# A change to a kernel

A Trainium2 kernel in raw Bass. Each change is traced through the code before it is run; then its result is given, and at the end why.

## The inputs

From the reference program:

~~~python
kernel_name = 'mk_conv_seq_d1_conv_nchw512_364b45'
_drawn_inputs = setup_inputs
def setup_inputs(seed: int = 0):
    np.random.seed(seed)
    _w = jnp.asarray
    def _rec_inputs():
        import jax
        import jax.numpy as jnp
        _gk = jax.random.key(seed)
        x = 7.22e-05 + 1 * jax.random.normal(jax.random.fold_in(_gk, 1), (16, 512, 32, 32), jnp.float32)
        return x
    x = _rec_inputs()
    def _L0_conv_setup():
        import jax, jax.numpy as jnp
        import numpy as np
        NUM_GROUPS = 32
        EPS = 1e-06
        def group_norm(x, gamma, beta):
            B, C, H, W = x.shape
            xg = x.reshape(B, NUM_GROUPS, C // NUM_GROUPS, H, W)
            mean = jnp.mean(xg, axis=(2, 3, 4), keepdims=True)
            var = jnp.var(xg, axis=(2, 3, 4), keepdims=True)
            xn = ((xg - mean) * jax.lax.rsqrt(var + EPS)).reshape(B, C, H, W)
            return xn * gamma[None, :, None, None] + beta[None, :, None, None]
        def conv1x1(x, w, b):
            return jnp.einsum('oc,bchw->bohw', w, x) + b[None, :, None, None]
        key = jax.random.key(seed)
        ks = jax.random.split(key, 10)
        B, C, H, W = (16, 512, 32, 32)
        s = 1.0 / np.sqrt(C)
        inp = {'hidden_states': jax.random.normal(ks[0], (B, C, H, W), dtype=jnp.float32), 'norm_gamma': jnp.ones((C,), dtype=jnp.float32), 'norm_beta': jnp.zeros((C,), dtype=jnp.float32), 'wq': jax.random.normal(ks[1], (C, C), dtype=jnp.float32) * s, 'bq': jnp.zeros((C,), dtype=jnp.float32), 'wk': jax.random.normal(ks[2], (C, C), dtype=jnp.float32) * s, 'bk': jnp.zeros((C,), dtype=jnp.float32), 'wv': jax.random.normal(ks[3], (C, C), dtype=jnp.float32) * s, 'bv': jnp.zeros((C,), dtype=jnp.float32), 'wo': jax.random.normal(ks[4], (C, C), dtype=jnp.float32) * s, 'bo': jnp.zeros((C,), dtype=jnp.float32)}
        return inp
    _L0_conv_all = _L0_conv_setup()
    _L0_conv_in = {k: v for k, v in _L0_conv_all.items() if k in ('norm_gamma', 'norm_beta', 'wq', 'bq', 'wk', 'bk', 'wv', 'bv', 'wo', 'bo', )}
    del _L0_conv_all
    return {
        "x": x,
        "L0_conv_norm_gamma": _L0_conv_in["norm_gamma"],
        "L0_conv_norm_beta": _L0_conv_in["norm_beta"],
        "L0_conv_wq": _L0_conv_in["wq"],
        "L0_conv_bq": _L0_conv_in["bq"],
        "L0_conv_wk": _L0_conv_in["wk"],
        "L0_conv_bk": _L0_conv_in["bk"],
        "L0_conv_wv": _L0_conv_in["wv"],
        "L0_conv_bv": _L0_conv_in["bv"],
        "L0_conv_wo": _L0_conv_in["wo"],
        "L0_conv_bo": _L0_conv_in["bo"],
    }
def setup_inputs(seed=0):
    import zlib
    import numpy as np
    out = dict(_drawn_inputs(seed))
    spreads = {'L0_conv_norm_gamma': (1.0, 0.2),
     'L0_conv_norm_beta': (0.0, 0.1),
     'L0_conv_bq': (0.0, 0.8),
     'L0_conv_bk': (0.0, 0.8),
     'L0_conv_bv': (0.0, 0.1),
     'L0_conv_bo': (0.0, 0.1)}
    factors = {}
    for name, (base, spread) in spreads.items():
        noise = np.random.default_rng([zlib.crc32(name.encode()), seed]).standard_normal(out[name].shape)
        drawn = base * np.exp(spread * noise) if base else spread * noise
        out[name] = jnp.asarray(drawn.astype(out[name].dtype))
    for name, factor in factors.items():
        out[name] = (out[name] * factor).astype(out[name].dtype)
    return out
~~~

## The kernel

This version passes the check below. Parts that the changes do not touch are left out, as marked.

~~~python
from contextlib import ExitStack
import concourse.bass as bass
from concourse import mybir
F32 = mybir.dt.float32
F32R = mybir.dt.float32r
ALU = mybir.AluOpType
ACT = mybir.ActivationFunctionType
MAX_ALL = bass.bass_isa.ReduceOp.max
ADD_ALL = bass.bass_isa.ReduceOp.add
AX = mybir.AxisListType
P = 128
GROUPS = 32
# ... lines 13 to 16 left out
T_ORDER = (4, 5, 2, 7, 6, 1, 3)
T_AT = {p: n + 1 for n, p in enumerate(T_ORDER)}
W_ORDER = (2, 1, 3, 4, 5, 7, 6)
# ... lines 20 to 27 left out
    (p, q) for pair in ((0, 1), (2, 3)) for p in (1, 6, 5, 3, 2, 4) for q in pair)
# ... lines 29 to 48 left out
def attention_program(nc, x, gamma, beta, wq, bq, wk, wv, bv, wo, bo, out):
    B, C, H, W = x.shape
    N = H * W
    KC = C // P
    NJ = N // P
    HALF = N // 2
    QUARTER = C // 2
    CG = C // GROUPS
    SCALE = float(C) ** -0.5
    PIECES = N * KC // HALF
    BLOCK = 32
    assert HALF == 512 and C == 512 and NJ == 2 * KC and P % CG == 0 and B >= 2
    x_d = x.rearrange("b (k p) h w -> b p k (h w)", p=P)
    out_d = out.rearrange("b (k p) h w -> b k p (h w)", p=P)
    w_d = {n: a.rearrange("(k p) n -> p k n", p=P) for n, a in (("q", wq), ("k", wk), ("v", wv), ("o", wo))}
# ... lines 64 to 67 left out
    with ExitStack() as ctx:
        def sb(name, shape, dt=F32):
            return ctx.enter_context(nc.sbuf_tensor(name, [P, *shape], dt))
        def sem(name):
            return ctx.enter_context(nc.semaphore(name))
        w_split = sb("w_split", [2, TW], F32R)
        wt_hi, wt_lo = (w_split[:, n, :].rearrange("p (b k n) -> p b k n", b=7, k=2) for n in range(2))
# ... lines 75 to 78 left out
        scores = sb("scores", [2 * NJ, HALF])
        room = sb("room", [8, HALF])
        red, wide = sb("red", [2, HALF]), sb("wide", [2, HALF])
        ident = sb("ident", [P])
        bq_s, vecs = sb("bq_s", [KC]), sb("vecs", [3, KC])
        gamma_s, beta_s, bo_s = (vecs[:, n, :] for n in range(3))
        t_bias, out_bias, wo_bv, t_step = sb("t_bias", [KC]), sb("out_bias", [KC]), sb("wo_bv", [KC]), sb("t_step", [2])
# ... lines 86 to 95 left out
        a21 = full[:, 0:2, HALF:N]
        for n, b_ in enumerate((S1, S3, S2, S4)):
            blocks[b_] = scores[:, 2 * n:2 * n + 2, :]
        first_blocks = {**blocks, S4: red[:]}
        snap_t = {"a": 6, "b": 7, "y": 14}
        sum_t = [{"D3": 8, "D1": 9, "D2": 10, "B11": 11, "B22": 12, "B21": 13},
                 {"D3": 5, "D1": 4, "D2": 0, "B11": 1, "B22": 2, "B21": 3}]
        snap_first = {"a": room[:, 1, :], "b": room[:, 3, :], "y": room[:, 5, :]}
        def t_snap(first, r, name):
            return snap_first[name] if first and r else scores[:, snap_t[name], :]
        def t_sum(first, r, name):
            return scores[:, 15 if first and r and name == "D3" else sum_t[r][name], :]
# ... lines 108 to 113 stand in the diff
        wvs_hi, wvs_lo, wot_hi, wot_lo = big_hi[:, 0:4, :], big_lo[:, 0:4, :], big_hi[:, 4:8, :], big_lo[:, 4:8, :]
# ... lines 115 to 122 stand in the diff
        bias_terms = [a[:, n, :] for a in (red, wide) for n in range(2)]
        b12_copy = red[:, 0, :].rearrange("p (k n) -> p k n", k=2)
        def low(a):
            return a[:, :, 0:QUARTER]
# ... lines 127 to 130 left out
        wv_from = {1: low(wov[0]), 2: low(wov[1]), 3: high(wov[1]), 4: wov_d[3], 5: wov_d[0], 6: wov_d[1], 7: wov_d[2]}
# ... lines 132 to 137 left out
        def v_snap(n, r):
            return room[:, 2 * n + r, :].rearrange("p (q n) -> p q n", q=2)
        v_sums = {"C11": 0, "C21": 1, "C22": 2}
        def v_block(a, x, r):
            rows = slice((KC if x in ("C21", "C22") else 0) + 2 * r, (KC if x in ("C21", "C22") else 0) + 2 * r + 2)
# ... lines 143 to 149 stand in the diff
        wq_in = [sem(f"wq_in{o}") for o in range(KC)]
        x0_in = [sem(f"x0_in{k}") for k in range(KC)]
        piece_in = [sem(f"piece_in{n}") for n in range(6)]
        full_in = [sem(f"full_in{k}") for k in range(KC)]
        kept_t_out, kept_v_out, wt_in, wvs_in = (sem(n) for n in ("kept_t_out", "kept_v_out", "wt_in", "wvs_in"))
        rest_in = sem("rest_in")
        out_stored = [sem(f"out_stored{n}") for n in range(8)]
        consts_set, max_all, sum_all, rstd_set, wv_split, reduce_begun = (
            sem(n) for n in ("consts_set", "max_all", "sum_all", "rstd_set", "wv_split", "reduce_begun"))
        primed = sem("primed")
        wkq_summed, wov_summed, wo_turned, bias_summed = (
            sem(n) for n in ("wkq_summed", "wov_summed", "wo_turned", "bias_summed"))
        t_summed, s_summed, v_summed, o_summed, p_used = (
            sem(n) for n in ("t_summed", "s_summed", "v_summed", "o_summed", "p_used"))
        wk_high, wq_high, wv_high, wot_high, b12_copied, wov_copied, wt_high, wvs_high = (
            sem(n) for n in ("wk_high", "wq_high", "wv_high", "wot_high", "b12_copied", "wov_copied", "wt_high",
                             "wvs_high"))
        h_full, h_high, t_snapped, t_high, s_snapped, c12_copied, v_high, exp_set, p_high = (
            sem(n) for n in ("h_full", "h_high", "t_snapped", "t_high", "s_snapped", "c12_copied", "v_high", "exp_set",
                             "p_high"))
        wk_split, wq_split, wot_split, wd_set, wdv_set, wt_split, wvs_split = (
            sem(n) for n in ("wk_split", "wq_split", "wot_split", "wd_set", "wdv_set", "wt_split", "wvs_split"))
        t_bias_set, biases_set, bv_used = sem("t_bias_set"), sem("biases_set"), sem("bv_used")
        terms_set, bias_step, filler_set = sem("terms_set"), sem("bias_step"), sem("filler_set")
        h_summed, h_split, t_added, t_split, s_added, v_split, p_split = (
            sem(n) for n in ("h_summed", "h_split", "t_added", "t_split", "s_added", "v_split", "p_split"))
        max_step, centred, sum_step, inv_set = (sem(n) for n in ("max_step", "centred", "sum_step", "inv_set"))
        zeros_set, bn_set, chan_set, group_step, var_set, scale_step = (
# ... lines 178 to 183 stand in the diff
                image(b, True)
            image(B - 1, False)
        def count(b, per_image, step):
            return b * per_image + step
        def t_count(b, first, per_row, r, step):
            return 2 * (step - 1) + r + 1 if first else count(b, 2 * per_row, per_row * r + step)
        MAX_STEPS, SUM_STEPS = 7, 6
        @block.sync
        def _(sp):
            for o in range(KC):
                sp.dma_start(wk_raw[:, o, :], w_d["k"][:, o, :]).then_inc(wk_in[o], 16)
                sp.dma_start(wq_raw[:, o, :], w_d["q"][:, o, :]).then_inc(wq_in[o], 16)
            for k in (2, 3, 0, 1):
                sp.dma_start(full[:, k, :], x_d[0][:, k, :]).then_inc(x0_in[k], 16)
            for o in range(KC):
# ... lines 199 to 204 stand in the diff
                sp.dma_start(out_d[b], x_d[b].rearrange("p k n -> k p n")).then_inc(rest_in, 16)
                def piece(n):
                    k, half = divmod(n, 2)
                    sp.dma_start(pieces[n % 6],
                                 x_d[b + 1][:, k, half * HALF:(half + 1) * HALF]).then_inc(piece_in[n % 6], 16)
                if more and not first:
                    sp.wait_ge(h_split, count(b, 7, 7))
                    for n in range(2):
                        piece(n)
                    sp.wait_ge(o_scaled, count(b, 8, 8))
                    for n in range(2, 6):
                        piece(n)
                if first:
# ... lines 218 to 226 stand in the diff
                if more:
                    for n in range(6, PIECES):
                        sp.wait_ge(bn_set, count(b, PIECES, PIECES + n - 5))
                        piece(n)
                    if first:
                        sp.dma_start(kept_v, w_split[:].bitcast(F32)).then_inc(kept_v_out, 16)
                    sp.wait_ge(bn_set, count(b, PIECES, 2 * PIECES))
                    for k, x in ((3, None), (2, "C22"), (1, "C21"), (0, "C11")):
                        if x:
                            sp.wait_ge(v_split, count(b, 8, VL_AT[x, 1]))
                        sp.dma_start(full[:, k, :], x_d[b + 1][:, k, :]).then_inc(full_in[k], 16)
                    sp.wait_ge(v_summed, count(b, 28, 28))
# ... lines 239 to 250 stand in the diff
            nc.gpsimd.memset(minus_half[:], -0.5).then_inc(consts_set, 1)
            nc.gpsimd.memset(primer[:], 1.0).then_inc(consts_set, 1)
            pool.wait_ge(consts_set, 3)
            nc.gpsimd.affine_select(out=ident[:], in_=ident[:], compare_op=ALU.not_equal, fill=1.0, base=0,
                                    pattern=[[-1, P]], channel_multiplier=1).then_inc(consts_set, 1)
            def low_wv(o):
                pool.wait_ge(wv_high, o + 1)
                nc.gpsimd.tensor_tensor(wvs_lo[:, o, :], wv_raw[:, o, :], wvs_hi[:, o, :].bitcast(F32),
                                        ALU.subtract).then_inc(wv_split, 1)
# ... lines 260 to 262 left out
            def prime():
                nc.gpsimd.partition_all_reduce(primer[:, 1:2], primer[:, 0:1], P, MAX_ALL).then_inc(primed, 1)
            pool.wait_ge(terms_set, KC)
            nc.gpsimd.tensor_tensor(wide[:], wide[:], red[:], ALU.add).then_inc(bias_step, 1)
            pool.wait_ge(bias_step, 1)
            nc.gpsimd.tensor_tensor(wide[:, 0, :], wide[:, 0, :], wide[:, 1, :], ALU.add).then_inc(bias_step, 1)
            deviation(0)
            pool.wait_ge(vec_in, 16 * len(vec_d))
            pool.wait_ge(rstd_set, 1)
            nc.gpsimd.tensor_tensor(h_scale[:], gamma_s, rstd[:], ALU.mult).then_inc(scale_step, 1)
            pool.wait_ge(scale_step, 1)
            nc.gpsimd.tensor_tensor(mean_scaled[:], chan_g_kv[:, :, 0], h_scale[:], ALU.mult).then_inc(scale_step, 1)
            pool.wait_ge(scale_step, 2)
            nc.gpsimd.tensor_tensor(h_shift[:], beta_s, mean_scaled[:], ALU.subtract).then_inc(scale_step, 1)
# ... lines 277 to 279 left out
            def image(b, more):
                for half in range(2):
                    pool.wait_ge(max_step, count(b, MAX_STEPS, MAX_STEPS))
                    pool.sem_inc(reduce_begun, 1)
                    nc.gpsimd.partition_all_reduce(wide[:, half, :], red[:, half, :], P, MAX_ALL).then_inc(max_all, 1)
                if more:
# ... lines 286 to 289 left out
                for half in range(2):
                    pool.wait_ge(centred, count(b, 8, 4 * half + 4))
                    pool.wait_ge(sum_step, count(b, SUM_STEPS, 3 * half + 3))
# ... lines 293 to 299 stand in the diff
                                   accum_op=ALU.add).then_inc(out_stored[n], 16)
            images(pool, image)
        @block.tensor
        def _(pe):
# ... lines 304 to 307 left out
            def cols(n):
                return slice(n * P, (n + 1) * P)
# ... lines 310 to 335 left out
            for o in range(KC):
                pe.wait_ge(wot_split, KC if o == 0 else o + 1)
                pe.wait_ge(wv_split, o + 1)
# ... lines 339 to 492 left out
        def _(act):
# ... lines 494 to 502 left out
            def normalise(b, k):
                act.wait_ge(scale_step, count(b, 3, 3))
                nc.scalar.activation(full[:, k, :], full[:, k, :], ACT.Identity, bias=h_shift[:, k:k + 1],
                                     scale=h_scale[:, k:k + 1]).then_inc(h_full, 1)
# ... lines 507 to 513 left out
            def high_wt(p):
# ... lines 515 to 518 left out
                nc.scalar.activation(wt_hi[:, p - 1, :, :], wt_from[p], ACT.Identity,
                                     scale=-1.0 if p == 2 else 1.0).then_inc(wt_high, 1)
            act.wait_ge(bq_in, 16)
            for o in range(KC):
                nc.scalar.activation(bias_terms[o], wk_raw[:, o, :], ACT.Identity,
                                     scale=bq_s[:, o:o + 1]).then_inc(terms_set, 1)
# ... lines 525 to 548 left out
            def high_wv(n):
                p = W_ORDER[n]
                if n == 0:
                    act.wait_ge(t_summed, 14)
                    act.wait_ge(kept_t_out, 16)
                    act.wait_ge(wov_copied, KC)
                if p in (4, 5, 6, 7):
                    act.wait_ge(wdv_set, {5: 1, 6: 2, 7: 3, 4: 4}[p])
                nc.scalar.copy(wt_hi[:, p - 1, :, :], wv_from[p]).then_inc(wvs_high, 1)
            def snap(b, r, n, name, at, first=False):
                act.wait_ge(t_summed, t_count(b, first, 7, r, at))
                if r == 1 and not first:
                    act.wait_ge(t_added, count(b, 12, C_AT[{"a": "D3", "b": "D2", "y": "D1"}[name]]))
                elif r == 1:
                    act.wait_ge(h_summed, 2)
                    act.wait_ge(h_split, 1)
                nc.scalar.copy(t_snap(first, r, name), bank[alpha_t[r]][:]).then_inc(t_snapped, 1)
            def high_t(b, r, name, first=False):
                p = PRODUCT_OF[name]
                if name == "D4":
                    act.wait_ge(t_summed, t_count(b, first, 7, r, T_AT[3]))
                    nc.scalar.copy(t_hi[:, OF_T[p], r, :], bank[alpha_t[r]][:]).then_inc(t_high, 1)
                else:
                    act.wait_ge(t_added, t_count(b, first, 6, r, C_AT[name]))
                    nc.scalar.copy(t_hi[:, OF_T[p], r, :], t_sum(first, r, name)).then_inc(t_high, 1)
# ... lines 574 to 585 left out
            def exponentials(b, half, n):
                j = half * NJ + 2 * G_PAIRS[n]
                act.wait_ge(centred, count(b, 8, half * 4 + n + 1))
                nc.scalar.activation(scores[:, j:j + 2, :], scores[:, j:j + 2, :], ACT.Exp,
                                     scale=SCALE).then_inc(exp_set, 1)
            def high_p(b, half, n):
# ... lines 592 to 597 left out
                nc.scalar.copy(p_hi[:, j, :], scores[:, half * NJ + j, :]).then_inc(p_high, 1)
            def bias_output(b, n, last=False):
                c = n % KC
                act.wait_ge(o_scaled, count(b, 8, (0 if last else 8) + n + 1))
                nc.scalar.activation(scaled(n), scaled(n), ACT.Identity,
                                     bias=out_bias[:, c:c + 1]).then_inc(o_done, 1)
            def first_parts():
# ... lines 605 to 615 left out
                for r in range(2):
                    high_t(0, r, "D3", True)
                high_h(0, 6, True)
                for r in range(2):
                    snap(0, r, 2, "y", T_AT[6], True)
                copy_wov(2)
                copy_wov(3)
                for name in G_ORDER[1:]:
                    for r in range(2):
                        high_t(0, r, name, True)
            def later_parts(b):
                act.wait_ge(h_split, count(b, 7, 7))
# ... lines 628 to 641 stand in the diff
                    high_t(b, r, "B11")
                    if r == 0:
                        snap(b, 1, 0, "a", T_AT[4])
                    high_t(b, r, "B22")
                    high_t(b, r, "B21")
            def image(b, more, first=False):
# ... lines 648 to 652 left out
                if first:
                    for n in range(3):
                        high_wv(n)
                for pair in range(2):
                    for n, p in enumerate((1, 6, 5)):
                        for q in (2 * pair, 2 * pair + 1):
                            act.wait_ge(s_summed, count(b, 28, S_AT[p, q]))
# ... lines 660 to 673 stand in the diff
                snap_v(b, 1, 1)
                exponentials(b, 0, 0)
                snap_v(b, 2, 0)
# ... lines 677 to 702 left out
                for n in range(NJ):
                    high_p(b, 1, n)
                    if more and n == 2:
                        next_full(0)
                    if more and 3 <= n < 6:
                        act.wait_ge(v_summed, count(b, 28, 28))
                        high_h(b + 1, n - 3)
                if more:
                    for n in range(3, 7):
                        high_h(b + 1, n)
                if first:
                    act.wait_ge(biases_set, 2)
# ... lines 715 to 721 stand in the diff
                image(b, True)
            image(B - 1, False)
        @block.vector
        def _(dve):
            def bn_piece(n, piece):
                nc.vector.bn_stats(bn[:, n, :], piece).then_inc(bn_set, 1)
            def next_piece(b, n):
                if n < 2 or n >= 6:
                    dve.wait_ge(piece_in[n % 6], count(b, 32, 16 * (n // 6 + 1)))
                else:
                    dve.wait_ge(piece_in[n], count(b, 16, 16))
                bn_piece(n, pieces[n % 6])
# ... lines 734 to 737 left out
            def group_average(b, at, out, of):
                nc.vector.transpose(turned[:], of).then_inc(group_step, 1)
                dve.wait_ge(group_step, count(b, 10, at + 1))
                nc.vector.tensor_reduce(sums[:], turned[:].rearrange("p (g d) -> p g d", d=CG), AX.X,
                                        ALU.add).then_inc(group_step, 1)
                dve.wait_ge(group_step, count(b, 10, at + 2))
                nc.vector.tensor_scalar(averages[:].rearrange("p (g d) -> p g d", d=CG),
                                        sums[:].unsqueeze(2).to_broadcast([P, BLOCK // CG, CG]), 1.0 / CG, None,
                                        ALU.mult).then_inc(group_step, 1)
                dve.wait_ge(group_step, count(b, 10, at + 3))
                nc.vector.transpose(out, averages[:]).then_inc(group_step, 1)
            def group_variance(b):
# ... lines 750 to 752 left out
                nc.vector.tensor_tensor(diff[:], chan_kv[:, :, 0], chan_g_kv[:, :, 0],
                                        ALU.subtract).then_inc(group_step, 1)
                dve.wait_ge(group_step, count(b, 10, 5))
                nc.vector.tensor_tensor(square[:, 0:KC], diff[:], diff[:], ALU.mult).then_inc(group_step, 1)
# ... lines 757 to 759 left out
                nc.vector.scalar_tensor_tensor(var_g[:], square_g[:, 0:KC], EPS, chan_g_kv[:, :, 1], ALU.add,
                                               ALU.add).then_inc(var_set, 1)
            def affine(b):
                dve.wait_ge(rstd_set, count(b, 1, 1))
                nc.vector.tensor_tensor(h_scale[:], gamma_s, rstd[:], ALU.mult).then_inc(scale_step, 1)
                dve.wait_ge(scale_step, count(b, 3, 1))
                nc.vector.tensor_tensor(mean_scaled[:], chan_g_kv[:, :, 0], h_scale[:],
                                        ALU.mult).then_inc(scale_step, 1)
                dve.wait_ge(scale_step, count(b, 3, 2))
                nc.vector.tensor_tensor(h_shift[:], beta_s, mean_scaled[:], ALU.subtract).then_inc(scale_step, 1)
            def sum_h(b, n, first=False):
                blocks_ = first_blocks if first else blocks
                if n == 0:
                    dve.wait_ge(h_full, count(b, KC, KC))
                    nc.vector.tensor_tensor(blocks[S1], a21, blocks[A22], ALU.add).then_inc(h_summed, 1)
                elif n == 1:
                    nc.vector.tensor_tensor(blocks[S3], blocks[A11], a21, ALU.subtract).then_inc(h_summed, 1)
                elif n == 2:
                    dve.wait_ge(h_summed, count(b, 4, 1))
                    nc.vector.tensor_tensor(blocks[S2], blocks[S1], blocks[A11], ALU.subtract).then_inc(h_summed, 1)
                else:
                    dve.wait_ge(h_summed, count(b, 4, 3))
                    nc.vector.tensor_tensor(blocks_[S4], blocks[A12], blocks[S2], ALU.subtract).then_inc(h_summed, 1)
            def low_h(b, n, first=False):
                a = (H_FIRST if first else H_ORDER)[n]
                dve.wait_ge(h_high, H_FIRST_HIGH_AT[a] if first else count(b, 7, n + 1))
                if a not in (A11, A12, A22):
                    dve.wait_ge(h_summed, count(b, 4, {S1: 1, S3: 2, S2: 3, S4: 4}[a]))
                nc.vector.tensor_tensor(h_lo[:, a, :, :], (first_blocks if first else blocks)[a], h_hi[:, a, :, :].bitcast(F32),
                                        ALU.subtract).then_inc(h_split, 1)
# ... lines 790 to 792 left out
            for o in range(KC):
                dve.wait_ge(wk_high, o + 1)
                nc.vector.tensor_tensor(wk_lo[:, o, :], wk_raw[:, o, :], wk_hi[:, o, :].bitcast(F32),
                                        ALU.subtract).then_inc(wk_split, 1)
                dve.wait_ge(wq_high, o + 1)
                nc.vector.tensor_tensor(wq_lo[:, o, :], wq_raw[:, o, :], wq_hi[:, o, :].bitcast(F32),
                                        ALU.subtract).then_inc(wq_split, 1)
# ... lines 800 to 803 left out
            dve.wait_ge(bn_set, PIECES)
            channel_stats(0)
            group_variance(0)
            for o in range(KC):
                dve.wait_ge(wot_high, o + 1)
                nc.vector.tensor_tensor(wot_lo[:, o, :], bank[KC + o], wot_hi[:, o, :].bitcast(F32),
                                        ALU.subtract).then_inc(wot_split, 1)
# ... lines 811 to 813 left out
            nc.vector.tensor_tensor(d1, b12_copy, b11, ALU.subtract).then_inc(wd_set, 1)
            dve.wait_ge(wd_set, 1)
            nc.vector.tensor_tensor(d2, b22, d1, ALU.subtract).then_inc(wd_set, 1)
            nc.vector.tensor_tensor(d3, b22, b12_copy, ALU.subtract).then_inc(wd_set, 1)
            dve.wait_ge(wd_set, 3)
            nc.vector.tensor_tensor(neg_d4, b21, d2, ALU.subtract).then_inc(wd_set, 1)
            dve.wait_ge(t_bias_set, 1)
            nc.vector.tensor_tensor(t_step[:], t_bias[:, 2:4], t_bias[:, 0:2], ALU.subtract).then_inc(biases_set, 1)
            for p in W_ORDER:
                dve.wait_ge(wt_high, max(W_AT[p], 3))
                if p == 2:
                    nc.vector.scalar_tensor_tensor(wt_lo[:, p - 1, :, :], wt_from[p], -1.0,
                                                   wt_hi[:, p - 1, :, :].bitcast(F32), ALU.mult,
                                                   ALU.subtract).then_inc(wt_split, 1)
                else:
                    nc.vector.tensor_tensor(wt_lo[:, p - 1, :, :], wt_from[p], wt_hi[:, p - 1, :, :].bitcast(F32),
                                            ALU.subtract).then_inc(wt_split, 1)
            low_h(0, 0, True)
            dve.wait_ge(wt_split, 7)
            dve.wait_ge(bias_summed, 1)
            dve.wait_ge(biases_set, 1)
# ... lines 835 to 844 stand in the diff
                    dve.wait_ge(t_added, t_count(b, first, 6, r, C_AT[other]))
                    return t_sum(first, r, other)
                if name == "D3":
                    dve.wait_ge(t_summed, t_count(b, first, 7, r, T_AT[5]))
                    dve.wait_ge(t_snapped, t_count(b, first, 3, r, 1))
                    op = nc.vector.scalar_tensor_tensor(o, bank[eps_t[r]][:], t_step[:, r:r + 1],
                                                        t_snap(first, r, "a"), ALU.add, ALU.subtract)
                elif name == "D1":
                    dve.wait_ge(t_summed, t_count(b, first, 7, r, T_AT[7]))
                    dve.wait_ge(t_snapped, t_count(b, first, 3, r, 3))
                    op = nc.vector.tensor_tensor(o, bank[beta_t[r]][:], t_snap(first, r, "y"), ALU.add)
                elif name == "D2":
                    dve.wait_ge(t_summed, t_count(b, first, 7, r, T_AT[1]))
                    dve.wait_ge(t_snapped, t_count(b, first, 3, r, 2))
                    op = nc.vector.scalar_tensor_tensor(o, bank[eps_t[r]][:], t_bias[:, 2 + r:3 + r],
                                                        t_snap(first, r, "b"), ALU.add, ALU.subtract)
                elif name == "B11":
                    op = nc.vector.tensor_tensor(o, made("D2"), t_sum(first, r, "D3"), ALU.subtract)
                elif name == "B22":
                    op = nc.vector.tensor_tensor(o, made("D2"), t_sum(first, r, "D1"), ALU.add)
                else:
                    dve.wait_ge(t_high, t_count(b, first, 7, r, G_AT[4]))
                    op = nc.vector.tensor_tensor(o, bank[alpha_t[r]][:], t_sum(first, r, "D2"), ALU.add)
                op.then_inc(t_added, 1)
            def low_t(b, r, name, first=False):
                p = PRODUCT_OF[name]
                dve.wait_ge(t_high, t_count(b, first, 7, r, G_AT[p]))
# ... lines 872 to 884 stand in the diff
                for name in C_ORDER[1:]:
                    for r in range(2):
                        add_t(0, r, name, True)
# ... lines 888 to 907 stand in the diff
                low_t(b, 0, "B22")
# ... lines 909 to 917 stand in the diff
                low_t(b, 1, "D2")
                low_t(b, 1, "D1")
                low_t(b, 1, "B22")
                low_t(b, 1, "B21")
            def add_s(b, name, q):
# ... lines 923 to 932 left out
                nc.vector.tensor_tensor(scores[:, o, :], bank[at][:], snap_s(q, n), ALU.add).then_inc(s_added, 1)
            halves = scores[:].rearrange("p (s j) n -> p s j n", s=2)
            def maximum(b, step, j):
                if step:
                    dve.wait_ge(max_step, count(b, MAX_STEPS, step))
                before = halves[:, :, 0, :] if step == 0 else red[:]
                nc.vector.tensor_tensor(red[:], before, halves[:, :, j, :], ALU.max).then_inc(max_step, 1)
            def centre(b, half, n):
                dve.wait_ge(max_all, count(b, 2, half + 1))
                j = half * NJ + 2 * G_PAIRS[n]
                nc.vector.tensor_tensor(scores[:, j:j + 2, :], scores[:, j:j + 2, :],
                                        wide[:, half, :].unsqueeze(1).to_broadcast([P, 2, HALF]),
                                        ALU.subtract).then_inc(centred, 1)
            def low_p(b, half, n):
                j = J_ORDER[n]
                dve.wait_ge(p_high, count(b, 16, half * NJ + n + 1))
                nc.vector.tensor_tensor(p_lo[:, j, :], scores[:, half * NJ + j, :], p_hi[:, j, :].bitcast(F32),
                                        ALU.subtract).then_inc(p_split, 1)
            def add_v(b, x, r):
# ... lines 952 to 954 left out
                nc.vector.tensor_tensor(o, v_pair(gamma_v[r]), o, ALU.add).then_inc(v_added, 1)
            def low_v(b, x, r):
# ... lines 957 to 962 left out
                nc.vector.tensor_tensor(v_block(v_lo, x, r), of, v_block(v_hi, x, r).bitcast(F32),
                                        ALU.subtract).then_inc(v_split, 1)
            def add_up(b, half):
# ... lines 966 to 968 left out
                nc.vector.tensor_tensor(e[:, 0:4, :], e[:, 0:4, :], e[:, 4:8, :], ALU.add).then_inc(sum_step, 1)
                dve.wait_ge(sum_step, at + 1)
                nc.vector.tensor_tensor(e[:, 0:2, :], e[:, 0:2, :], e[:, 2:4, :], ALU.add).then_inc(sum_step, 1)
                dve.wait_ge(sum_step, at + 2)
                nc.vector.tensor_tensor(red[:, half, :], e[:, 0, :], e[:, 1, :], ALU.add).then_inc(sum_step, 1)
            def inverse(b, half):
# ... lines 975 to 981 left out
                nc.vector.transpose(wide[:, half, :].rearrange("p (n s) -> p n s", s=BLOCK),
                                    column[:].unsqueeze(2).to_broadcast([P, HALF // BLOCK, BLOCK])).then_inc(inv_set, 1)
            def output(b, n):
                half, c = divmod(n, KC)
# ... lines 986 to 1000 stand in the diff
                nc.vector.tensor_tensor(wov_d[2], v22, v12, ALU.subtract).then_inc(wdv_set, 1)
# ... lines 1002 to 1021 stand in the diff
                    first_weights()
                else:
                    make_t(b)
                step = 0
                for pair in range(2):
                    q0, q1 = 2 * pair, 2 * pair + 1
                    if more and pair == 0 and not first:
                        for n in range(6):
                            next_piece(b, n)
                    if more and pair == 1 and not first:
                        dve.wait_ge(bn_set, count(b + 1, PIECES, PIECES))
# ... lines 1033 to 1040 stand in the diff
                    if first and pair == 1:
                        dve.wait_ge(bn_set, count(b + 1, PIECES, PIECES))
                    if more and pair == 1:
                        channel_stats(b + 1)
                        group_variance(b + 1)
                    add_s(b, "C11", q0)
# ... lines 1047 to 1063 stand in the diff
                add_v(b, "C22", 0)
                centre(b, 0, 3)
                add_v(b, "C22", 1)
                low_v(b, "C12", 0)
# ... lines 1068 to 1093 left out
                if more:
                    for n in range(3):
                        low_h(b + 1, n)
                    dve.wait_ge(sum_step, count(b, SUM_STEPS, 3))
                    for n in range(4):
                        sum_h(b + 1, n)
# ... lines 1100 to 1102 left out
                for n in range(KC):
                    output(b, n)
                if more:
                    for n in range(3, 7):
# ... lines 1107 to 1114 stand in the diff
            image(B - 1, False)
_TAKEN = {"x": "x", "L0_conv_norm_gamma": "gamma", "L0_conv_norm_beta": "beta", "L0_conv_wq": "wq",
          "L0_conv_bq": "bq", "L0_conv_wk": "wk", "L0_conv_wv": "wv", "L0_conv_bv": "bv",
          "L0_conv_wo": "wo", "L0_conv_bo": "bo"}
# ... lines 1119 to 1133 left out
~~~

## The check

Each version is built for the chip and then run in the instruction-level simulator with its race detector on. The run must end, and the outputs must be finite and agree with the reference within bounds. A version can fail by a data race, a semaphore race, a deadlock, NaN or inf, wrong values, a read of memory that it has not written, or a refusal by the build. The simulator fills memory that was never written with NaN and refuses most reads of bytes that still belong to an earlier tile.

## Change 1, to the kernel above

~~~diff
--- before.py
+++ after.py
@@ -108,6 +108,7 @@
         pieces = [a[:, n, :] for a, n in ((room, 6), (room, 7), (red, 0), (red, 1), (wide, 0), (wide, 1))]
         def scaled(n):
             return scores[:, (NJ + n) if n < KC else n - KC, :]
+        rest = room[:, 7, :]
         def snap_s(q, n):
             return room[:, 3 * (q % 2) + n, :]
         wq_raw, wk_raw, wo_raw, wv_raw = (scores[:, n * KC:(n + 1) * KC, :] for n in range(4))
@@ -115,8 +116,7 @@
         wq_hi, wq_lo, wk_hi, wk_lo = big_hi[:, 8:12, :], big_lo[:, 8:12, :], big_hi[:, 12:16, :], big_lo[:, 12:16, :]
         wov = (wide[:], room[:, 6:8, :])
         wov_d = [scores[:, n, :].rearrange("p (k n) -> p k n", k=2) for n in (10, 11, 14, 15)]
-        wo_again = [scores[:, n, :] for n in (2, 3, 10, 11)]
-        bv_rows, wo_bv_terms = scores[:, 6, :], scores[:, 7, :]
+        bv_rows, wo_bv_terms = scores[:, 13, :], scores[:, 12, :]
         psum = ctx.enter_context(nc.psum_tensor("psum", [P, 8, 512], F32))
         bank = [psum[:, n, :] for n in range(8)]
         wkq, wd_t = psum[:, 0:4, :], scores[:, 0:4, :]
@@ -143,7 +143,7 @@
             return a[:, rows, slice(QUARTER, C) if x in ("C12", "C22") else slice(0, QUARTER)]
         def o_bank(n):
             return bank[n]
-        bq_in, vec_in, bv_in, wo_back = sem("bq_in"), sem("vec_in"), sem("bv_in"), sem("wo_back")
+        bq_in, vec_in, bv_in = sem("bq_in"), sem("vec_in"), sem("bv_in")
         wo_in = [sem(f"wo_in{o}") for o in range(KC)]
         wv_in = [sem(f"wv_in{o}") for o in range(KC)]
         wk_in = [sem(f"wk_in{o}") for o in range(KC)]
@@ -178,6 +178,7 @@
             sem(n) for n in ("zeros_set", "bn_set", "chan_set", "group_step", "var_set", "scale_step"))
         v_snapped, v_added = sem("v_snapped"), sem("v_added")
         turn_step, o_scaled, o_done = sem("turn_step"), sem("o_scaled"), sem("o_done")
+        rest_held, last_added, last_stored = sem("rest_held"), sem("last_added"), sem("last_stored")
         block = ctx.enter_context(nc.Block())
         def images(engine, image):
             with engine.Fori(0, B - 1) as b:
@@ -199,6 +200,8 @@
                 sp.dma_start(wo_raw[:, o, :], w_d["o"][:, o, :]).then_inc(wo_in[o], 16)
             for o in range(KC):
                 sp.dma_start(wv_raw[:, o, :], w_d["v"][:, o, :]).then_inc(wv_in[o], 16)
+            sp.wait_ge(wv_split, KC)
+            sp.dma_start(bv_rows, bv.partition_broadcast(P)).then_inc(bv_in, 16)
             sp.wait_ge(wt_split, 7)
             sp.dma_start(kept_t, w_split[:].bitcast(F32)).then_inc(kept_t_out, 16)
             def image(b, more, first=False):
@@ -218,9 +221,6 @@
                     sp.wait_ge(wvs_split, 7)
                     for n in range(6):
                         piece(n)
-                    for c in range(KC):
-                        sp.dma_start(wo_again[c], w_d["o"][:, c, :]).then_inc(wo_back, 16)
-                    sp.dma_start(bv_rows, bv.partition_broadcast(P)).then_inc(bv_in, 16)
                 else:
                     sp.wait_ge(t_summed, count(b, 14, 14))
                     sp.dma_start(w_split[:].bitcast(F32), kept_v).then_inc(wvs_in, 16)
@@ -239,12 +239,19 @@
                     if first:
                         sp.wait_ge(kept_v_out, 16)
                     sp.dma_start(w_split[:].bitcast(F32), kept_t).then_inc(wt_in, 16)
+                else:
+                    sp.wait_ge(h_split, count(b, 7, 7))
+                    sp.dma_start(rest, x_d[b][:, KC - 1, HALF:N]).then_inc(rest_held, 16)
+                    sp.wait_ge(rest_in, count(b, 16, 16))
+                    sp.wait_ge(last_added, 1)
+                    sp.dma_start(out_d[b, KC - 1, :, HALF:N], scaled(2 * KC - 1)).then_inc(last_stored, 16)
             image(0, True, True)
             with sp.Fori(1, B - 1) as b:
                 image(b, True)
             image(B - 1, False)
             for n in range(2 * KC):
-                sp.wait_ge(out_stored[n], 16 * B)
+                sp.wait_ge(out_stored[n], 16 * (B if n < 2 * KC - 1 else B - 1))
+            sp.wait_ge(last_stored, 16)
         @block.gpsimd
         def _(pool):
             nc.gpsimd.memset(ident[:], 0.0).then_inc(consts_set, 1)
@@ -293,7 +300,7 @@
                     pool.sem_inc(reduce_begun, 1)
                     nc.gpsimd.partition_all_reduce(wide[:, half, :], red[:, half, :], P, ADD_ALL).then_inc(sum_all, 1)
                 pool.wait_ge(rest_in, count(b, 16, 16))
-                for n in range(2 * KC):
+                for n in range(2 * KC if more else 2 * KC - 1):
                     half, c = divmod(n, KC)
                     pool.wait_ge(o_done, count(b, 8, n + 1))
                     pool.dma_start(out_d[b, c, :, half * HALF:(half + 1) * HALF], scaled(n),
@@ -628,14 +635,14 @@
                 for r in range(2):
                     if r == 0:
                         snap(b, r, 0, "a", T_AT[4])
-                        for n in (KC, KC + 1):
+                    snap(b, r, 1, "b", T_AT[2])
+                    high_t(b, r, "D3")
+                    if r == 0:
+                        for n in range(KC, 2 * KC - 1):
                             bias_output(b, n, last=True)
-                    snap(b, r, 1, "b", T_AT[2])
+                    snap(b, r, 2, "y", T_AT[6])
                     if r == 0:
-                        for n in (KC + 2, KC + 3):
-                            bias_output(b, n, last=True)
-                    high_t(b, r, "D3")
-                    snap(b, r, 2, "y", T_AT[6])
+                        bias_output(b, 2 * KC - 1, last=True)
                     high_t(b, r, "D1")
                     high_t(b, r, "D2")
                     high_t(b, r, "D4")
@@ -660,14 +667,13 @@
                             if pair == 1:
                                 act.wait_ge(s_added, count(b, 12, ADD_AT[("C11", "C21", "C22")[n], q - 2]))
                             nc.scalar.copy(snap_s(q, n), bank[alpha_s[q % 2]][:]).then_inc(s_snapped, 1)
-                            if first and pair == 0 and n < 2:
-                                high_wv(3 + 2 * n + q)
                     for q in (2 * pair, 2 * pair + 1):
                         act.wait_ge(s_summed, count(b, 28, S_AT[3, q]))
                         act.wait_ge(t_split, count(b, 14, 14))
-                        if first and pair == 1:
-                            act.wait_ge(bv_used, KC)
                         nc.scalar.copy(scores[:, NJ + q, :], bank[alpha_s[q % 2]][:]).then_inc(c12_copied, 1)
+                    if first and pair == 0:
+                        for n in range(3, 7):
+                            high_wv(n)
                 snap_v(b, 0, 0)
                 snap_v(b, 0, 1)
                 snap_v(b, 1, 0)
@@ -715,7 +721,7 @@
                 for n in range(KC):
                     bias_output(b, n)
                 if not more:
-                    for n in range(KC, 2 * KC):
+                    for n in range(KC, 2 * KC - 1):
                         bias_output(b, n)
             image(0, True, True)
             with act.Fori(1, B - 1) as b:
@@ -835,10 +841,6 @@
             dve.sem_inc(o_scaled, 8)
             sum_h(0, 0, True)
             sum_h(0, 1, True)
-            low_h(0, 1, True)
-            low_h(0, 2, True)
-            low_h(0, 3, True)
-            sum_h(0, 2, True)
             def add_t(b, r, name, first=False):
                 o = t_sum(first, r, name)
                 def made(other):
@@ -872,13 +874,31 @@
                 of = bank[alpha_t[r]][:] if name == "D4" else t_sum(first, r, name)
                 nc.vector.tensor_tensor(t_lo[:, OF_T[p], r, :], of, t_hi[:, OF_T[p], r, :].bitcast(F32),
                                         ALU.subtract).then_inc(t_split, 1)
+            def row_dots(c):
+                if c:
+                    dve.wait_ge(bv_used, c)
+                nc.vector.tensor_tensor_reduce(out=wo_bv_terms, in0=wo_raw[:, c, :], in1=bv_rows, scale=1.0,
+                                               scalar=0.0, op0=ALU.mult, op1=ALU.add,
+                                               accum_out=wo_bv[:, c:c + 1]).then_inc(bv_used, 1)
             def make_first_t():
+                low_h(0, 1, True)
+                low_h(0, 2, True)
+                dve.wait_ge(bv_in, 16)
+                dve.wait_ge(vec_in, 16 * len(vec_d))
+                for c in (0, 1):
+                    row_dots(c)
+                low_h(0, 3, True)
+                sum_h(0, 2, True)
                 dve.wait_ge(wov_summed, KC)
                 add_t(0, 0, "D3", True)
                 low_h(0, 4, True)
                 low_h(0, 5, True)
                 sum_h(0, 3, True)
                 add_t(0, 1, "D3", True)
+                for c in (2, 3):
+                    row_dots(c)
+                dve.wait_ge(bv_used, KC)
+                nc.vector.tensor_tensor(out_bias[:], wo_bv[:], bo_s, ALU.add).then_inc(biases_set, 1)
                 low_h(0, 6, True)
                 low_t(0, 0, "D3", True)
                 low_t(0, 1, "D3", True)
@@ -888,20 +908,23 @@
                 for name in L_ORDER[1:]:
                     for r in range(2):
                         low_t(0, r, name, True)
+            def left(b, n):
+                dve.wait_ge(out_stored[n], count(b, 16, 0))
+            def begin_t(b):
+                left(b, 0)
+                add_t(b, 0, "D3")
             def make_t(b):
-                for n in range(KC):
-                    dve.wait_ge(out_stored[n], count(b, 16, 0))
-                add_t(b, 0, "D3")
                 low_t(b, 0, "D3")
+                left(b, 1)
                 add_t(b, 0, "D1")
+                left(b, 2)
                 add_t(b, 0, "D2")
+                left(b, 3)
                 add_t(b, 0, "B11")
                 add_t(b, 0, "B22")
                 add_t(b, 0, "B21")
                 low_t(b, 0, "D4")
                 low_t(b, 0, "B11")
-                for n in range(KC, 2 * KC):
-                    dve.wait_ge(out_stored[n], count(b, 16, 0))
                 add_t(b, 1, "D3")
                 low_t(b, 0, "D2")
                 low_t(b, 0, "D1")
@@ -909,9 +932,13 @@
                 low_t(b, 0, "B21")
                 low_t(b, 1, "D3")
                 add_t(b, 1, "D1")
+                left(b, 4)
                 add_t(b, 1, "D2")
+                left(b, 5)
                 add_t(b, 1, "B11")
+                left(b, 6)
                 add_t(b, 1, "B22")
+                left(b, 7)
                 add_t(b, 1, "B21")
                 low_t(b, 1, "D4")
                 low_t(b, 1, "B11")
@@ -986,15 +1013,15 @@
                 dve.wait_ge(o_summed, count(b, 8, n + 1))
                 dve.wait_ge(inv_set, count(b, 2, half + 1))
                 nc.vector.tensor_tensor(scaled(n), o_bank(n)[:], wide[:, half, :], ALU.mult).then_inc(o_scaled, 1)
+            def low_wv(n):
+                p = W_ORDER[n]
+                dve.wait_ge(wvs_high, n + 1)
+                nc.vector.tensor_tensor(wt_lo[:, p - 1, :, :], wv_from[p], wt_hi[:, p - 1, :, :].bitcast(F32),
+                                        ALU.subtract).then_inc(wvs_split, 1)
             def first_weights():
                 dve.wait_ge(t_split, 14)
                 dve.wait_ge(wov_copied, KC)
                 v12, v11, v21, v22 = high(wov[0]), low(wov[0]), low(wov[1]), high(wov[1])
-                def low_wv(n):
-                    p = W_ORDER[n]
-                    dve.wait_ge(wvs_high, n + 1)
-                    nc.vector.tensor_tensor(wt_lo[:, p - 1, :, :], wv_from[p], wt_hi[:, p - 1, :, :].bitcast(F32),
-                                            ALU.subtract).then_inc(wvs_split, 1)
                 nc.vector.tensor_tensor(wov_d[0], v12, v11, ALU.subtract).then_inc(wdv_set, 1)
                 dve.wait_ge(wdv_set, 1)
                 nc.vector.tensor_tensor(wov_d[1], v22, wov_d[0], ALU.subtract).then_inc(wdv_set, 1)
@@ -1002,20 +1029,8 @@
                 dve.wait_ge(wdv_set, 2)
                 nc.vector.tensor_tensor(wov_d[3], v21, wov_d[1], ALU.subtract).then_inc(wdv_set, 1)
                 dve.wait_ge(wdv_set, 4)
-                for n in range(7):
+                for n in range(3):
                     low_wv(n)
-            def first_bias():
-                dve.wait_ge(wo_back, 16 * KC)
-                dve.wait_ge(bv_in, 16)
-                for c in range(KC):
-                    if c:
-                        dve.wait_ge(bv_used, c)
-                    nc.vector.tensor_tensor_reduce(out=wo_bv_terms, in0=wo_again[c], in1=bv_rows, scale=1.0,
-                                                   scalar=0.0, op0=ALU.mult, op1=ALU.add,
-                                                   accum_out=wo_bv[:, c:c + 1]).then_inc(bv_used, 1)
-                dve.wait_ge(bv_used, KC)
-                dve.wait_ge(vec_in, 16 * len(vec_d))
-                nc.vector.tensor_tensor(out_bias[:], wo_bv[:], bo_s, ALU.add).then_inc(biases_set, 1)
             def image(b, more, first=False):
                 if first:
                     make_first_t()
@@ -1033,8 +1048,8 @@
                     add_s(b, "C22", q0)
                     add_s(b, "C22", q1)
                     if first and pair == 0:
-                        for n in range(6):
-                            next_piece(b, n)
+                        for n in range(3, 7):
+                            low_wv(n)
                     if more and pair == (1 if first else 0):
                         for n in range(6, 8):
                             next_piece(b, n)
@@ -1047,17 +1062,21 @@
                     add_s(b, "C11", q1)
                     dve.wait_ge(c12_copied, count(b, 4, 2 * pair + 2))
                     dve.wait_ge(s_added, count(b, 12, ADD_AT["C11", q1]))
-                    for j in (q0, q1) if pair else (q1,):
-                        maximum(b, step, j)
-                        step += 1
+                    late = first and pair == 0
+                    if not late:
+                        for j in (q0, q1) if pair else (q1,):
+                            maximum(b, step, j)
+                            step += 1
                     add_s(b, "C21", q0)
                     add_s(b, "C21", q1)
                     dve.wait_ge(s_added, count(b, 12, ADD_AT["C21", q1]))
-                    for j in (KC + q0, KC + q1):
+                    if late:
+                        for n in range(6):
+                            next_piece(b, n)
+                        dve.wait_ge(bn_set, PIECES + 6)
+                    for j in ((q1,) if late else ()) + (KC + q0, KC + q1):
                         maximum(b, step, j)
                         step += 1
-                    if first and pair == 0:
-                        first_bias()
                 centre(b, 0, 0)
                 centre(b, 0, 1)
                 centre(b, 0, 2)
@@ -1107,8 +1126,15 @@
                         low_h(b + 1, n)
                     dve.wait_ge(h_split, count(b + 1, 7, 7))
                 inverse(b, 1)
+                if more:
+                    begin_t(b + 1)
                 for n in range(KC, 2 * KC):
                     output(b, n)
+                if not more:
+                    dve.wait_ge(o_scaled, count(b, 8, 4 * KC))
+                    dve.wait_ge(rest_held, 16)
+                    nc.vector.scalar_tensor_tensor(scaled(2 * KC - 1), scaled(2 * KC - 1), out_bias[:, KC - 1:KC], rest,
+                                                   ALU.add, ALU.add).then_inc(last_added, 1)
             image(0, True, True)
             with dve.Fori(1, B - 1) as b:
                 image(b, True)
~~~

### Trace

1. Hunks in order.
- `rest = room[:, 7, :]` is new. `bv_rows` moves to scores row 13 and `wo_bv_terms` to row 12; `wo_again` and `wo_back` go.
- `rest_held`, `last_added`, `last_stored` are new.
- SP loads bv after `wv_split`; the four wo reloads go; the last image gets a rest load and a direct store; the final waits change.
- Pool issues seven stores in the last image.
- ACT `later_parts` is reordered, `high_wv` 3..6 move after pair 0's C12 copies, the `bv_used` wait goes, and the last bias goes.
- DVE: `row_dots` in `make_first_t`; `begin_t`/`left`; `low_wv` split 3+4; first-image pieces and maxima move; a final add.

2. Do new rows 12 and 13 hold live data when bv arrives? With KC = 4, `wq_raw, wk_raw, wo_raw, wv_raw` are scores rows 0-3, 4-7, 8-11, 12-15, so both rows are wv. SP's `sp.wait_ge(wv_split, KC)` needs all four Pool subtractions complete, each of which reads `wv_raw[:, o, :]` after `wv_high`. Those close the printed readers. The next writers are `t_sum` row 0 B22 (row 12) and B21 (row 13), both after `dve.wait_ge(bv_used, KC)` on DVE.

3. `row_dots(c)` reads wo rows 8..11. Were they loaded, as DVE sees it? DVE earlier waits `wot_high` for all four, which follows PE's transposes of wo; PE's own wait on `wo_in` is in a left-out line. Are the rows overwritten too soon? `add_t(0, 0, "D3", True)` writes row 8, after `row_dots(1)` waited `bv_used` 1, so dot 0 is complete. Dots 2 and 3 read rows 10 and 11 before D2 (row 10) and B11 (row 11). D1 on row 9 also follows `bv_used` 4. The layout of `w_d["o"]` is that of the removed reload, so the values match.

4. Scratch row 12 is rewritten by each dot: c = 1, 2, 3 wait `bv_used` 1, 2, 3. `out_bias` waits 4 and `vec_in`. `biases_set` gets 1 from `t_step`, then 2 here; ACT's `biases_set, 2` is met.

5. Can the earlier `bv_in` wait lock up? It needs `wv_split`, from Pool, from ACT's `wv_high`. DVE has already done `low_h` 0..2 and `sum_h` 0, 1. The old order also required `wov_summed` before D3, and PE's wov products wait `wv_split`. Only `low_h(0, 3)` and `sum_h(0, 2)` now sit behind it. ACT's order around `wv_high` is left out; nothing printed makes it wait for those two.

6. The removed ACT wait on `bv_used` guarded rows 10 and 11, written by `scores[:, NJ + q, :]` at pair 1, q = 2, 3. Those rows are also `wov_d[0]` and `wov_d[1]`. Their readers are ACT `high_wv` 3.. (which DVE's `low_wv` waits for through `wvs_high`) and DVE `low_wv` 3..6, after the subtractions in `first_weights`. Does anything order the DVE reads before ACT's write? In pair 1 ACT waits `s_added` at C11, C21, C22 for q-2 = 0, 1. DVE issues `low_wv` 3..6 after C22 and before C11 and C21 of pair 0, on one in-order queue, so reaching the C21 count puts those reads behind. Ordered.

7. Rows 14 and 15 (`wov_d[2]`, `[3]`) get C22 of pair 1 from DVE. `low_wv` waits `wvs_high` 4..7 first, so ACT's reads are over.

8. Does the moved `high_wv`/`low_wv` pair form a cycle? ACT reaches `high_wv(3)` after the three snaps and the C12 copies of q = 0, 1, which need `s_summed` for p = 3. That product lies in `alpha_s`, freed by ACT's own snaps. DVE stops at `low_wv(3)` with C22 already added. C11 and C21 wait behind, but p = 3 has no printed need of them. No cycle shows.

9. First-image pieces go to room 6, 7, red and wide after `wvs_split` 7. The wov readers precede that on DVE, and ACT's through `wvs_high`. Maxima write red, which holds pieces 2 and 3; `late` moves them after six `bn_piece` calls and `dve.wait_ge(bn_set, PIECES + 6)` = 14. The steps are j = 1, 4, 5 as 0, 1, 2, with j = 0 as the seed; pair 1 gives 2, 3, 6, 7. That is seven, equal to `MAX_STEPS`. SP's pieces 6 and 7 need bn_set 9 and 10, available.

10. `begin_t(b + 1)` now stands before outputs 4..7. It writes row 8, which is `scaled(0)`; `left` waits `out_stored[0]` at 16(b+1), reached after image b's store. That store needs ACT's bias 0 from output 0, issued before `inverse(b, 1)`, and Pool's sums, complete by that inverse. Good.

11. It also waits `t_summed` 2 and `t_snapped` 1 of image b+1. PE's products 4 and 5 of row half 0 need at most `h_split` 7, which DVE has passed, and the kept_t reload by SP. They also need free PSUM banks: `o_bank(n)` is bank n, and banks 4..7 stay unread until after `begin_t`. The values of `alpha_t[0]` and `eps_t[0]`, and PE's `o_scaled` waits, are left out. If either bank were 4 or above, this would lock up. That remains an open risk, not a finding.

12. ACT then: snap a, snap b (`t_summed` 3, alpha freed by snap a), `high_t` D3 (needs `t_added` from `begin_t`, before the outputs), biases 4..6, snap y, bias 7. DVE meanwhile runs the four outputs without waiting on ACT, then `low_t` D3 after `t_high`. No cycle among these.

13. The spread `left` waits match rows: r = 0 D1, D2, B11 write 9, 10, 11 = `scaled(1..3)`; r = 1 D2, B11, B22, B21 write 0..3 = `scaled(4..7)`. D3 and D1 of r = 1 use 5 and 4, which no store reads. Outputs 4..7 still need wide; SP reloads wide and red only at `o_scaled` 8(b+1)+8, after output 7.

14. Last image. Room 7 last held the second half of `full[:, 3, :]`, part of A22, whose readers precede h_split 7B, SP's wait. `snap_s` and `v_snap` stay in rows 0..5. DVE waits `o_scaled` 8(B-1)+16, the seed 8 plus 8B, then `rest_held`. Operands are SBUF fp32 with a [P,1] scalar, legal, and add channel block 3, half 1, matching n = 7. SP stores after `rest_in` 16B and `last_added`, so the copy of x cannot land later. Pool's seven accumulates touch other regions. `out_stored[7]` ends at 16(B-1), as waited.

15. Weighing: every printed overwrite has an ordering line, and the counts agree. The riskiest new access is `begin_t`'s row 8 write and its PSUM read ahead of outputs 4..7; `left(b, 0)` closes the row, and only the unseen bank numbers could turn it into a hang. The second is ACT's write to rows 10 and 11, closed by the `s_added` wait for C21. The forecast is a pass, with deadlock as the residual.

Verdict before the run: it passes the check (chance of passing: 77 in 100).

### Result

The version passed the check. It also gave the right result on a Trainium2 chip.

## Why change 1 passed

A near version failed with a data race:

~~~text
RaceCondition: Single-core race (core 0)
WRITE(red) without proper synchronization with prior op WRITE(red) that updates piece_in2 to 16, but this WRITE only waited on piece_in2 >= 0. The prior op is SDMA packets on HWDGE queue of SP (qSPDynamicHW) engines 0,1,2,3,4,5,6,7,8,9,10,11,12,13,14,15 (#25 on engine 0).
Prior Instruction I-80 :  SP DMACopy out=[dt.float32@red_set:[[1024, 128], [1, 512]]] in=[dt.float32@in_x_set+655360:[[1024, 128], [1, 512]]] queue=qSPDynamicHW mode=Copy oob_is_err=True cce_op=AluOpType.bypass single_packet=False ant_dge_precooked=True  update:S[piece_in2]+=16
[cut]
~~~

From that version to this one:

~~~diff
--- before.py
+++ after.py
@@ -1063,16 +1063,19 @@
                     dve.wait_ge(c12_copied, count(b, 4, 2 * pair + 2))
                     dve.wait_ge(s_added, count(b, 12, ADD_AT["C11", q1]))
-                    for j in (q0, q1) if pair else (q1,):
-                        maximum(b, step, j)
-                        step += 1
+                    late = first and pair == 0
+                    if not late:
+                        for j in (q0, q1) if pair else (q1,):
+                            maximum(b, step, j)
+                            step += 1
                     add_s(b, "C21", q0)
                     add_s(b, "C21", q1)
                     dve.wait_ge(s_added, count(b, 12, ADD_AT["C21", q1]))
-                    for j in (KC + q0, KC + q1):
+                    if late:
+                        for n in range(6):
+                            next_piece(b, n)
+                        dve.wait_ge(bn_set, PIECES + 6)
+                    for j in ((q1,) if late else ()) + (KC + q0, KC + q1):
                         maximum(b, step, j)
                         step += 1
-                    if first and pair == 0:
-                        for n in range(6):
-                            next_piece(b, n)
                 centre(b, 0, 0)
                 centre(b, 0, 1)
~~~

The version holds. The change's easiest break is `red`, which does two jobs: `pieces[2]` and `pieces[3]` are its two rows, and every `maximum` writes all of `red[:]`.

In image 0 SP issues `piece(n)` for n 0 to 5 after `sp.wait_ge(wvs_split, 7)`, a count that DVE's own `low_wv` brings to 7 in pair 0. From then on, the transfers may land while DVE goes on.

In the near version, pair 0 ran its maxima before `next_piece(b, 2)`, so the first write of `red` had waited on nothing for the transfer. The message says so: a write of `red` that waited only on `piece_in2 >= 0`, against SP's copy into `red`. The printed part does not name the later instruction; likely it is `maximum(b, 0, 1)`.

Here `late` puts six `next_piece` calls, with their `piece_in` waits, before all three maxima. `dve.wait_ge(bn_set, PIECES + 6)`, 14 with `PIECES` 8, then holds the maxima until those reads are complete. The kernel before the change took the six pieces right after C22, ahead of any maximum.

The deciding rule is from the code and the message: a buffer that a DMA fills may be overwritten only once the transfer is known complete, as after a wait on that DMA's semaphore.

The trace in hindsight. Step 9 decided it: it saw that the maxima write `red`, which holds pieces 2 and 3, and closed this with the six pieces and the wait for 14. Its seven maximum steps and the 9 and 10 for pieces 6 and 7 recount correctly. Step 15 ranked the row 8 write as riskier, but the near version failed on `red`. Steps 3, 5, 8, 10 and 11 leaned on left-out lines (PE's waits, ACT's order around `wv_high`, `inverse`, the bank numbers). The pass, in the simulator and on the chip, settles the open doubt of step 11: `begin_t` ahead of outputs 4 to 7 does not lock up.

To carry over. When a change moves DMA loads into a buffer that later serves as an accumulator, check that the consumer's wait on each load's semaphore stands before the accumulator's first write, in the first trip too.
